# A change to a kernel

A Trainium2 kernel in Tile for eight cores. Each change is traced through the code before it is run; then its result is given, and at the end why.

## The inputs

From the reference program:

~~~python
kernel_name = 'mk_sandwich_d1_jaxref_r4_e4b3e1'
~~~

The reference program's inputs, by name, type and shape, before any split over the cores:

~~~text
L0_attn_x: bfloat16 [8, 512, 256]
L0_attn_W_qkv: bfloat16 [768, 256]
L0_attn_W_o: bfloat16 [256, 256]
L0_attn_W_LTM: bfloat16 [16, 16, 16]
L0_attn_V_gs: bfloat16 [16]
L0_attn_V_T0: bfloat16 [16]
L0_attn_beta_tau: bfloat16 [16]
L0_attn_beta_gm: bfloat16 [16]
L0_attn_C_ch: bfloat16 [16]
L0_attn_gamma: bfloat16 [16]
L0_attn_alpha_ppd: bfloat16 [1]
L0_attn_IC_threshold: bfloat16 [1]
L0_ffn_W_fc: bfloat16 [1024, 256]
L0_ffn_W_proj: bfloat16 [256, 1024]
~~~

## The kernel

This version passes the check below.

~~~python
import ml_dtypes
import numpy as np
from concourse import mybir
from concourse.replica_groups import CoreAddress, get_dma_mask_from_physical, logical_to_physical_core_id
F32, F16, BF16 = mybir.dt.float32, mybir.dt.float16, mybir.dt.bfloat16
ALU = mybir.AluOpType
ACT = mybir.ActivationFunctionType
EPS = 1e-5
SCALE = 256.0
def input_shard_spec():
    eight = ("core_a", "core_b", "hbm")
    return {"L0_attn_x": (eight, None, None), "L0_ffn_W_fc": (eight, None), "L0_ffn_W_proj": (None, eight)}
def _spike_thresholds(beta=0.9, threshold=1.0, steps=5):
    f = np.float32
    def count(y):
        mem, n = f(0), 0
        for _ in range(steps):
            reset = f(1.0) if mem - f(threshold) > 0 else f(0.0)
            mem = f(f(f(beta) * mem) + y) - f(reset * f(threshold))
            n += int(mem - f(threshold) > 0)
        return n
    res = []
    for k in range(1, steps + 1):
        lo, hi = f(0), f(4)
        while True:
            mid = f((np.float64(lo) + np.float64(hi)) / 2)
            if mid <= lo or mid >= hi:
                break
            if count(mid) >= k:
                hi = mid
            else:
                lo = mid
        res.append(float(lo))
    return res
def _constants():
    p = np.arange(128)
    eye = np.eye(128)
    blk = (p[:, None] // 16 == p[None, :] // 16).astype(np.float64)
    perm = np.zeros((128, 128))
    perm[p, (p % 16) * 8 + p // 16] = 1
    ind = (p[:, None] % 16 == np.arange(16)[None, :]).astype(np.float64)
    mh = (p[:, None] // 16 == np.arange(8)[None, :]).astype(np.float64)
    sel = np.zeros((128, 4, 128))
    for g in range(2):
        sel[g * 8 + p % 8, g, p] = 1
        sel[g * 8 + p // 16, 2 + g, p] = 1
    cb = np.concatenate([eye, eye - blk / 16, blk / 16, perm, ind, mh], 1)
    dl, h = np.meshgrid(np.arange(4), np.arange(8), indexing="ij")
    me = ((p[:, None, None] // 8 % 4 == dl) & (p[:, None, None] % 8 == h)).reshape(128, 32)
    ch = np.concatenate([eye, np.repeat(me, 16, axis=1), mh], 1)
    cen = (np.eye(256) - 1 / 256).reshape(2, 128, 256).transpose(1, 0, 2).reshape(128, 512)
    return (cb.astype(ml_dtypes.bfloat16), sel[:16].reshape(16, 512).astype(ml_dtypes.bfloat16),
            ch.astype(np.float16), cen.astype(np.float16))
def kernel(tc, ins, outs):
    nc = tc.nc
    x_in, out = ins["L0_attn_x"], outs[0]
    theta = _spike_thresholds()
    cb_np, sel_np, ch_np, cen_np = _constants()
    cb_d = nc.inline_tensor(cb_np, name="const_bf")
    sel_d = nc.inline_tensor(sel_np, name="const_sel")
    ch_d = nc.inline_tensor(ch_np, name="const_fp")
    cen_d = nc.inline_tensor(cen_np, name="const_cen")
    v, s, pe, gp = nc.vector, nc.scalar, nc.tensor, nc.gpsimd
    E = mybir.EngineType
    with (
        tc.sbuf_pool(name="res", bufs=1) as res,
        tc.sbuf_pool(name="wk", bufs=3) as wk,
        tc.sbuf_pool(name="w2", bufs=2) as w2,
        tc.sbuf_pool(name="w4", bufs=4) as w4,
    ):
      with (
        tc.psum_pool(name="pev", bufs=2) as pev,
        tc.psum_pool(name="pp", bufs=2) as pp,
        tc.psum_pool(name="ps", bufs=1) as ps,
        tc.psum_pool(name="py", bufs=1) as py,
      ):
        s.preload_act_table_set("natural_log_exp_and_others")
        def T(shape, dt, name):
            return res.tile(shape, dt, name=name)
        def bank(name="sm", dt=F32, shape=None):
            pool = {"sm": ps, "P": pp, "y": py, "ev": pev}[name]
            return pool.tile([128] + list(shape or [512]), dt, name=name)
        def ev():
            return pev.tile([128, 2, 512], F32, name="ev")
        zz = T([128, 512], BF16, "zz")
        v.memset(zz[:], 0.0)
        xb = T([128, 4, 256], BF16, "xb")
        xv = x_in[:, :, :].rearrange("o (c j) d -> c (o j) d", j=4)
        wqkv = T([128, 6, 256], BF16, "wqkv")
        wqv = ins["L0_attn_W_qkv"][:, :].rearrange("(b p) d -> p b d", p=128)
        cb = T([128, cb_np.shape[1]], BF16, "cb")
        selt = T([16, 512], BF16, "selt")
        ch = T([128, ch_np.shape[1]], F16, "ch")
        cen = T([128, 2, 256], F16, "cen")
        wn = T([128, 2, 16], BF16, "wn")
        pr = [T([16, 4], BF16, f"pr{i}") for i in range(2)]
        wo = T([128, 2, 256], BF16, "wo")
        wfl = T([128, 4, 128], BF16, "wfl")
        def param(eng, i):
            n = ["V_gs", "V_T0", "beta_tau", "C_ch", "beta_gm", "gamma", "alpha_ppd", "IC_threshold"][i]
            src = ins["L0_attn_" + n][:].rearrange("(h o) -> h o", o=1)
            eng.dma_start(out=pr[i // 4][:, i % 4 : i % 4 + 1], in_=src if i < 6 else src.broadcast_to([16, 1]))
        nc.sync.dma_start(out=xb[:, 0:2], in_=xv[:, 0:2])
        s.dma_start(out=xb[:, 2:4], in_=xv[:, 2:4])
        gp.dma_start(out=wn[:], in_=ins["L0_attn_W_LTM"][:, :, :].rearrange("(g h) d e -> (h d) g e", g=2))
        nc.sync.dma_start(out=wqkv[:, 2:6], in_=wqv[:, 2:6])
        param(gp, 2)
        param(s, 0)
        nc.sync.dma_start(out=cb[:], in_=cb_d[:, :])
        param(gp, 3)
        param(s, 1)
        nc.sync.dma_start(out=selt[:], in_=sel_d[:, :])
        nc.sync.dma_start(out=ch[:], in_=ch_d[:, :])
        param(gp, 4)
        param(gp, 5)
        nc.sync.dma_start(out=wqkv[:, 0:2], in_=wqv[:, 0:2])
        param(nc.sync, 6)
        param(nc.sync, 7)
        nc.sync.dma_start(out=wfl[:, 0:2], in_=ins["L0_ffn_W_fc"][:, :].rearrange("p (b d) -> p b d", b=2))
        nc.sync.dma_start(out=wfl[:, 2:4], in_=ins["L0_ffn_W_proj"][:, :].rearrange("(b p) d -> p b d", p=128))
        nc.sync.dma_start(out=wo[:], in_=ins["L0_attn_W_o"][:, :].rearrange("(b p) d -> p b d", p=128))
        nc.sync.dma_start(out=cen[:], in_=cen_d[:, :].rearrange("p (k d) -> p k d", k=2))
        identb, mcen, j16, permc, ind, mhb = (
            cb[:, 0:128], cb[:, 128:256], cb[:, 256:384], cb[:, 384:512], cb[:, 512:528], cb[:, 528:536])
        sel = selt[:].rearrange("p (q m) -> p q m", q=4)
        identh, mexp, mhh = ch[:, 0:128], ch[:, 128:640], ch[:, 640:648]
        XR = T([128, 4, 2, 4, 4, 4, 8], F16, "XR")
        S = T([128, 8, 514], F16, "S")
        rd = T([128, 4, 2, 16], F16, "rd")
        rp = T([128, 5, 2, 16], F32, "rp")
        rc4 = T([128, 2, 4, 4, 128], F32, "rc4")
        every = [T([128, 7, 256], BF16, f"every{j}") for j in range(4)]
        mine = [T([128, 256], BF16, f"mine{j}") for j in range(4)]
        wfp = T([128, 4, 128], F16, "wfp")
        wfT8 = T([128, 8, 512], F16, "wfT8")
        cc_ctx = tc.collective(replica_groups=[list(range(8))], shared_outs=[e[:] for e in every] + [wfT8[:]], sems=5)
        cc = cc_ctx.__enter__()
        order = tc.manual_schedule(engines={E.PE, E.DVE, E.Activation, E.Pool})
        order.__enter__()
        for e in every:
            gp.memset(e[:].rearrange("p r d -> p (r d)").bitcast(mybir.dt.uint32), 0)
        gp.memset(S[:, :, 0:1], 0.0)
        gp.memset(rd[:, 3], 1.0)
        gp.memset(rp[:, 0], 1.0)
        def rstd_of(var, name, n, eps=EPS, scale=1.0):
            t = w2.tile([128, n], F32, name="ln_" + name)
            s.activation(t[:], var, ACT.Ln, bias=eps, scale=scale)
            r = w2.tile([128, n], F32, name="rs_" + name)
            s.activation(r[:], t[:], ACT.Exp, scale=-0.5)
            return r
        def warm(n):
            w = ev()
            for _ in range(n):
                pe.matmul(w[:, 0], zz[:, 0:128], zz[:], start=True, stop=True)
        warm(9)
        st1 = T([128, 4, 6], F32, "st1")
        mv1 = T([128, 4, 2], F32, "mv1")
        rs1 = [None, None]
        for h in range(2):
            for j in (2 * h, 2 * h + 1):
                v.bn_stats(st1[:, j, :], xb[:, j, :])
            for j in (2 * h, 2 * h + 1):
                v.bn_aggr(mv1[:, j, :], st1[:, j, :])
            rs1[h] = rstd_of(mv1[:, 2 * h : 2 * h + 2, 1], "l1", 2)
        wqT = T([128, 2, 256], F16, "wqT")
        wkT = T([128, 2, 256], F16, "wkT")
        wvT = T([128, 2, 2, 16, 8], F16, "wvT")
        tk = bank(shape=[2, 256])
        for kt in range(2):
            for g in range(2):
                pe.matmul(tk[:, kt, g * 128 : (g + 1) * 128], wqkv[:, 2 + g, kt * 128 : (kt + 1) * 128], mcen, start=True, stop=True)
        s.copy(wkT[:], tk[:])
        bd = T([128, 2, 8, 16], BF16, "bd")
        for g in range(2):
            gp.tensor_tensor(
                bd[:, g], mhb.unsqueeze(2).broadcast_to([128, 8, 16]), wn[:, g].unsqueeze(1).broadcast_to([128, 8, 16]), op=ALU.mult)
        gp.memset(XR[:].rearrange("p j g q l m h -> p (j g q l m h)").bitcast(mybir.dt.uint32), 0)
        xn = T([128, 4, 256], F16, "xn")
        xnT = T([128, 2, 4, 128], F16, "xnT")
        tps = []
        for h in range(2):
            tps.append(bank("P", F16, [2, 2, 128]))
            for j in (2 * h, 2 * h + 1):
                v.tensor_scalar(xn[:, j, :], xb[:, j, :], mv1[:, j, 0:1], rs1[h][:, j % 2 : j % 2 + 1], op0=ALU.subtract, op1=ALU.mult)
                for kt in range(2):
                    pe.transpose(tps[h][:, kt, j % 2, :], xn[:, j, kt * 128 : (kt + 1) * 128], identh)
            s.copy(xnT[:, :, 2 * h : 2 * h + 2, :], tps[h][:])
            if h == 0:
                tv = bank("ev", BF16, [4, 128])
                for kt in range(2):
                    for g in range(2):
                        pe.transpose(tv[:, kt * 2 + g, :], wqkv[:, 4 + g, kt * 128 : (kt + 1) * 128], identb)
        s.copy(wvT[:].rearrange("p k g d h -> p (k g) d h"), tv[:].rearrange("p k (h d) -> p k d h", h=8))
        nm1 = T([128, 4], F32, "nm1")
        def per_head(dst, t):
            for i in range(4):
                pe.matmul(dst[:, i // 2, (i % 2) * 8 : (i % 2) * 8 + 4], sel[:, i, :], t[:], start=True, stop=True)
        pv_ps = bank(shape=[6, 16])
        pe.matmul(pv_ps[:, 0:2, :], permc, wn[:], start=True, stop=True)
        for g in range(2):
            pe.matmul(pv_ps[:, 2 + g, :], bd[:, g].rearrange("p h e -> p (h e)"), ind, start=True, stop=True)
        per_head(pv_ps[:, 4:6, :], pr[0])
        pvs = T([128, 6, 16], F32, "pvs")
        v.tensor_copy(pvs[:, 0:4], pv_ps[:, 0:4])
        v.tensor_copy(pvs[:, 4:6].rearrange("p a (b i) -> p a b i", i=8)[:, :, :, 0:4], pv_ps[:, 4:6].rearrange("p a (b i) -> p a b i", i=8)[:, :, :, 0:4])
        pv = pvs[:, 0:4, :]
        prm = pvs[:, 4:6, :].rearrange("p a (b i) -> p (a b) i", i=8)
        def project(lhs, t):
            for kt in range(2):
                pe.matmul(t, lhs(kt), xnT[:, kt].rearrange("p j c -> p (j c)"), start=kt == 0, stop=kt == 1)
        q16 = [T([128, 512], F16, f"q16_{g}") for g in range(2)]
        k16 = [T([128, 512], F16, f"k16_{g}") for g in range(2)]
        v16 = [T([128, 512], F16, f"v16_{g}") for g in range(2)]
        qz = [T([128, 4, 128], F16, f"qz_{g}") for g in range(2)]
        ksq = [T([128, 512], BF16, f"ksq_{g}") for g in range(2)]
        kps = [None, None]
        def k_proj(g):
            kps[g] = bank("y")
            project(lambda kt: wkT[:, kt, g * 128 : (g + 1) * 128], kps[g][:])
            s.activation(ksq[g][:], kps[g][:], ACT.Square)
        def v_proj(g, name):
            vp = bank(name)
            project(lambda kt: wvT[:, kt, g].rearrange("p d h -> p (d h)"), vp[:])
            return vp
        def q_proj(g, name):
            qp = bank(name)
            project(lambda kt: wqT[:, kt, g * 128 : (g + 1) * 128], qp[:])
            s.copy(q16[g][:], qp[:])
        def q_zero(g):
            gp.tensor_copy(qz[g][:].rearrange("p j c -> p (j c)"), q16[g][:])
            gp.memset(qz[g][:, :, 0:1], 0.0)
        def k_var(g, name):
            kv = bank(name)
            pe.matmul(kv[:], j16, ksq[g][:], start=True, stop=True)
            kl = w2.tile([128, 512], F32, name="kl")
            s.activation(kl[:], kv[:], ACT.Ln, bias=EPS)
            return kl
        def k_exp(kl):
            s.activation(kl[:], kl[:], ACT.Exp, scale=-0.5)
        def k_norm(g, kl):
            v.tensor_tensor(k16[g][:], kps[g][:], kl[:], op=ALU.mult)
        def b16(ap):
            return ap.broadcast_to([128, 4, 16])
        def b2(i):
            return prm[:, 2:4, i : i + 1].broadcast_to([128, 2, 16])
        def bb(i):
            return prb[:, :, i : i + 1].broadcast_to([128, 2, 16])
        k_proj(0)
        dv = T([128, 4, 1], F32, "dv")
        v.tensor_tensor(dv[:], prm[:, :, 0:1], prm[:, :, 1:2], op=ALU.subtract)
        V4 = T([128, 4, 16], F32, "V4")
        v.tensor_tensor(V4[:], pv, b16(dv[:]), op=ALU.add)
        ab = T([128, 4, 16], F32, "ab")
        v.scalar_tensor_tensor(ab[:], V4[:], -1.0, V4[:], op0=ALU.mult, op1=ALU.max)
        s.activation(ab[:], ab[:], ACT.Exp, scale=-1.0)
        s.activation(ab[:], ab[:], ACT.Ln, bias=1.0)
        nbt = T([128, 4, 1], F32, "nbt")
        v.reciprocal(nbt[:], prm[:, :, 3:4])
        v.scalar_tensor_tensor(nbt[:], prm[:, :, 2:3], -1.0, nbt[:], op0=ALU.mult, op1=ALU.mult)
        wB = T([128, 2, 16], F16, "wB")
        XW = T([128, 2, 16, 8], F16, "XW")
        gp.tensor_scalar(wB[:], pv[:, 2:4, :], SCALE, None, op0=ALU.mult)
        gp.tensor_tensor(
            XW[:].rearrange("p g d h -> p (g d) h"), wB[:].rearrange("p g d -> p (g d)").unsqueeze(2).broadcast_to([128, 32, 8]),
            mhh.unsqueeze(1).broadcast_to([128, 32, 8]), op=ALU.mult)
        gp.tensor_scalar(nm1[:], mv1[:, :, 0], -1.0, None, op0=ALU.mult)
        vp0 = v_proj(0, "P")
        tq = bank(dt=BF16, shape=[2, 256])
        for kt in range(2):
            for g in range(2):
                pe.transpose(tq[:, kt, g * 128 : (g + 1) * 128], wqkv[:, g, kt * 128 : (kt + 1) * 128], identb)
        v.tensor_copy(v16[0][:], vp0[:])
        v.tensor_copy(wqT[:], tq[:])
        kl0 = k_var(0, "P")
        sp = T([128, 4, 16], F32, "sp")
        v.scalar_tensor_tensor(sp[:], V4[:], 0.0, ab[:], op0=ALU.max, op1=ALU.add)
        lnr = T([128, 4, 16], F32, "lnr")
        v.tensor_tensor(lnr[:], sp[:], b16(nbt[:]), op=ALU.mult)
        for j in range(3):
            s.activation(rd[:, j], lnr[:, 0:2], ACT.Exp, scale=float(3 - j))
        k_exp(kl0)
        XE = T([128, 2, 4, 32, 16], F16, "XE")
        def build_xe(g, a, b):
            m = slice(a * 8, b * 8)
            n = (b - a) * 8
            v.tensor_tensor(
                XE[:, g, :, m],
                mexp.rearrange("p (m e) -> p m e", e=16)[:, m].unsqueeze(1).broadcast_to([128, 4, n, 16]),
                rd[:, :, g].unsqueeze(2).broadcast_to([128, 4, n, 16]),
                op=ALU.mult,
            )
        pb_ps = bank(shape=[2, 16])
        per_head(pb_ps, pr[1])
        prb = T([128, 2, 4], F32, "prb")
        v.tensor_copy(prb[:], pb_ps[:, 1].rearrange("p (b i) -> p b i", i=8)[:, :, 0:4])
        warm(3)
        sg = T([128, 2, 16], F32, "sg")
        v.tensor_tensor(sg[:], V4[:, 2:4], sp[:, 2:4], op=ALU.subtract)
        th = T([128, 2, 16], F32, "th")
        v.tensor_tensor(th[:], sp[:, 2:4], b2(2), op=ALU.mult)
        v.tensor_tensor(th[:], th[:], bb(3), op=ALU.subtract)
        build_xe(0, 0, 1)
        v.tensor_tensor(th[:], th[:], bb(2), op=ALU.mult)
        v.tensor_single_scalar(th[:], th[:], 30.0, op=ALU.min)
        s.activation(rp[:, 4], lnr[:, 2:4], ACT.Exp, scale=4.0)
        s.activation(sg[:], sg[:], ACT.Exp)
        s.activation(th[:], th[:], ACT.Exp, scale=2.0)
        for w in (1, 2, 3):
            s.activation(rp[:, w], lnr[:, 2:4], ACT.Exp, scale=float(w))
        def build_rc4(g, dl):
            src = rp[:, 4, g].rearrange("p (q l) -> p q l", l=4)[:, :, dl : dl + 1].broadcast_to([128, 4, 128])
            if g == 0:
                gp.tensor_copy(rc4[:, g, dl], src)
            else:
                s.copy(rc4[:, g, dl], src)
            gp.memset(rc4[:, g, dl, :, 0:1], 0.0)
        for dl in range(4):
            build_rc4(0, dl)
        k_norm(0, kl0)
        build_xe(0, 1, 4)
        y16 = [T([128, 512], F16, f"y16_{g}") for g in range(2)]
        ys, ves, Us, Gs, rs_, qks = [None] * 2, {}, {}, {}, {}, {}
        def expand(u):
            g, dl = divmod(u, 4)
            ves[u] = wk.tile([128, 4, 512], F16, name="ve")
            Us[u] = wk.tile([128, 4, 512], F16, name="U")
            for i in range(2):
                e = ev()
                for j in range(4):
                    for q in (2 * i, 2 * i + 1):
                        pe.matmul(
                            e[:, q % 2, j * 128 : (j + 1) * 128],
                            XE[q * 32 : (q + 1) * 32, g, j, dl * 8 : (dl + 1) * 8].rearrange("p h e -> p (h e)"),
                            v16[g][q * 32 : (q + 1) * 32, j * 128 : (j + 1) * 128],
                            start=True, stop=True)
                s.copy(ves[u][:, 2 * i : 2 * i + 2, :], e[:])
        def outer(u, i, eng):
            pair = slice(2 * i, 2 * i + 2)
            eng.tensor_tensor(
                Us[u][:, pair, :], ves[u][:, pair, :], k16[u // 4][:].unsqueeze(1).broadcast_to([128, 2, 512]), op=ALU.mult)
        def state_mm(u):
            P = bank("P")
            for j in range(4):
                pe.matmul(P[:].rearrange("p (q c) -> p q c", q=4), identh, Us[u][:, :, j * 128 : (j + 1) * 128], start=j == 0, stop=j == 3)
            return P
        def scan(u, P):
            g, dl = divmod(u, 4)
            v.tensor_tensor_scan(S[:, u, 1:513], rc4[:, g, dl].rearrange("p q c -> p (q c)"), P[:], 0.0, op0=ALU.mult, op1=ALU.add)
        def query(u):
            g = u // 4
            G = Gs[u] = wk.tile([128, 4, 4, 128], F16, name="G")
            v.tensor_tensor(
                G[:], S[:, u, 0:512].rearrange("p (q c) -> p q c", q=4).unsqueeze(2).broadcast_to([128, 4, 4, 128]),
                qz[g][:].unsqueeze(1).broadcast_to([128, 4, 4, 128]), op=ALU.mult)
        def lag_qk(g, l, eng):
            n = (4 - l) * 128
            qk = qks[g, l] = wk.tile([128, 512], F16, name="qk")
            eng.tensor_tensor(qk[:, 0:n], q16[g][:, l * 128 : 512], k16[g][:, 0:n], op=ALU.mult)
        def lag_z(g, l):
            n = (4 - l) * 128
            z = bank()
            pe.matmul(z[:, 0:n], XB[:, l, g].rearrange("p d h -> p (d h)"), qks[g, l][:, 0:n], start=True, stop=True)
            z16 = wk.tile([128, 512], F16, name="z16")
            s.copy(z16[:, 0:n], z[:, 0:n])
            rs_[g, l] = z16
        def lag_r(g, l):
            n = (4 - l) * 128
            r16 = wk.tile([128, 512], F16, name="r16")
            v.tensor_tensor(r16[:, 0:n], rs_[g, l][:, 0:n], v16[g][:, 0:n], op=ALU.mult)
            rs_[g, l] = r16
        def lag_acc(g, l):
            pe.matmul(ys[g][:, l * 128 : 512], identh, rs_[g, l][:, 0 : 512 - l * 128], start=False, stop=False, skip_group_check=True)
        def open_y(g):
            ys[g] = bank("y")
            pe.matmul(ys[g][:], XW[:, g].rearrange("p d h -> p (d h)"), q16[g][:], start=True, stop=False, skip_group_check=True)
        def readout(u):
            g, dl = divmod(u, 4)
            for j in range(4):
                for q in range(4):
                    pe.matmul(
                        ys[g][q * 32 : (q + 1) * 32, j * 128 : (j + 1) * 128],
                        XR[:, j, g, q, dl].rearrange("p m h -> p (m h)"),
                        Gs[u][:, q, j, :], start=False, stop=dl == 3, skip_group_check=True)
        expand(0)
        warm(3)
        q_proj(0, "P")
        q_zero(0)
        k_proj(1)
        expand(1)
        vp1 = v_proj(1, "sm")
        outer(0, 0, v)
        gb = T([128, 2, 1], F32, "gb")
        v.scalar_tensor_tensor(gb[:], prb[:, :, 0:1], SCALE, prb[:, :, 1:2], op0=ALU.mult, op1=ALU.mult)
        cf = T([128, 2, 16], F32, "cf")
        v.tensor_tensor(cf[:], sp[:, 2:4], sg[:], op=ALU.mult)
        v.tensor_scalar_add(th[:], th[:], 1.0)
        v.reciprocal(th[:], th[:])
        outer(0, 1, v)
        v.tensor_scalar(th[:], th[:], -2.0, 1.0, op0=ALU.mult, op1=ALU.add)
        v.tensor_tensor(cf[:], cf[:], gb[:].broadcast_to([128, 2, 16]), op=ALU.mult)
        v.tensor_tensor(cf[:], cf[:], th[:], op=ALU.mult)
        CR = T([128, 5, 2, 16], F32, "CR")
        v.tensor_tensor(CR[:], rp[:], cf[:].unsqueeze(1).broadcast_to([128, 5, 2, 16]), op=ALU.mult)
        XB = T([128, 4, 2, 16, 8], F16, "XB")
        gp.tensor_tensor(
            XB[:].rearrange("p l g d h -> p (l g d) h"),
            CR[:, 0:4].rearrange("p l g d -> p (l g d)").unsqueeze(2).broadcast_to([128, 128, 8]),
            mhh.unsqueeze(1).broadcast_to([128, 128, 8]), op=ALU.mult)
        def build_xr():
            v.tensor_tensor(
                XR[:].rearrange("p j g q l m h -> p (j g q) (l m) h")[:, :, 0:16:5, :],
                CR[:, 1:5].rearrange("p w g (q l) -> p (w g q) l", l=4).unsqueeze(3).broadcast_to([128, 32, 4, 8]),
                mhh.unsqueeze(1).unsqueeze(1).broadcast_to([128, 32, 4, 8]), op=ALU.mult)
        woT = T([128, 2, 256], F16, "woT")
        wop = T([128, 4, 16, 8], F16, "wop")
        def wo_t():
            to = bank(shape=[2, 256])
            for g in range(2):
                for b in range(2):
                    pe.matmul(to[:, g, :], wop[:, b * 2 + g].rearrange("p d h -> p (d h)"), cen[:, b, :], start=b == 0, stop=b == 1)
            s.copy(woT[:], to[:])
        def ffn_weights():
            tf = bank(dt=BF16, shape=[4, 128])
            for b in range(4):
                pe.transpose(tf[:, b, :], wfl[:, b, :], identb)
            s.copy(wfp[:], tf[:])
            inc = cc.remote_dma_broadcast_einops(
                wfT8[:], wfp[:].rearrange("p b f -> p (b f)"), remote_sem=cc.sems[4], repeat="R p f -> S p R f")
            cc.wait_inc(cc.sems[4], inc, acquire=[wfT8[:]])
        z_at = {1: [(0, 0)], 2: [(0, 1)], 3: [(0, 2), (0, 3)], 4: [(1, 0), (1, 3)], 5: [(1, 1), (1, 2)]}
        Ps = {0: state_mm(0)}
        s.copy(v16[1][:], vp1[:])
        expand(2)
        kl1 = k_var(1, "sm")
        outer(1, 0, v)
        for u in range(8):
            if u < 7:
                if u == 0:
                    outer(1, 1, v)
                Ps[u + 1] = state_mm(u + 1)
            if u > 0:
                for gl in z_at.get(u - 2, ()):
                    lag_acc(*gl)
            if u == 1:
                k_exp(kl1)
                k_norm(1, kl1)
            scan(u, Ps[u])
            if u == 0:
                build_xe(1, 0, 1)
            if u < 6:
                outer(u + 2, 0, gp)
                outer(u + 2, 1, v)
            for gl in z_at.get(u - 1, ()):
                lag_r(*gl)
            query(u)
            if u == 0:
                build_xr()
                build_xe(1, 1, 4)
            if u == 1:
                open_y(0)
            if 1 <= u <= 4:
                readout(u - 1)
            if u < 5:
                expand(u + 3)
            for gl in z_at.get(u, ()):
                lag_z(*gl)
            for gl in z_at.get(u + 1, ()):
                lag_qk(*gl, gp)
            if u == 0:
                q_proj(1, "sm")
            if u == 1:
                q_zero(1)
                ffn_weights()
            if 2 <= u < 6:
                build_rc4(1, u - 2)
            if u == 4:
                gp.tensor_copy(wop[:], wo[:].rearrange("p b (g h d) -> p (b g) d h", g=2, h=8))
            if u == 5:
                s.activation(y16[0][:], ys[0][:], ACT.Copy, scale=1.0 / SCALE)
                wo_t()
                open_y(1)
                readout(4)
            if u == 6:
                readout(5)
            if u == 7:
                readout(6)
        readout(7)
        for h in range(2):
            s.activation(y16[1][:, h * 256 : (h + 1) * 256], ys[1][:, h * 256 : (h + 1) * 256], ACT.Copy, scale=1.0 / SCALE)
        order.__exit__(None, None, None)
      with (
        tc.psum_pool(name="pa", bufs=4) as pa,
        tc.psum_pool(name="ph", bufs=2) as ph,
        tc.psum_pool(name="pb", bufs=2) as pb,
      ):
        order = tc.manual_schedule(engines={E.PE})
        order.__enter__()
        w8 = wfT8[:].rearrange("p r (b f) -> p r b f", b=4)
        st = [{} for _ in range(4)]
        def sumsq(src, name, bias=None):
            a = w4.tile([128, 1], F32, name="ss" + name)
            junk = w4.tile([128, 256], F16, name="junk")
            s.activation(junk[:], src, ACT.Square, bias=0.0 if bias is None else bias, accum_out=a[:])
            return a
        def t0(j):
            op = st[j]["op"] = pa.tile([128, 256], F32, name="pa")[:]
            for g in range(2):
                pe.matmul(op, y16[g][:, j * 128 : (j + 1) * 128], woT[:, g, :], start=g == 0, stop=g == 1)
            st[j]["rs"] = rstd_of(sumsq(op, "a")[:], f"a{j}", 1, scale=1 / 256)
        def t1(j):
            x2 = st[j]["x2"] = w4.tile([128, 256], F32, name="x2")
            v.scalar_tensor_tensor(x2[:], st[j]["op"], st[j]["rs"][:], xb[:, j, :], op0=ALU.mult, op1=ALU.add)
            st[j]["rsb"] = rstd_of(sumsq(x2[:], "b", nm1[:, j : j + 1])[:], f"b{j}", 1, scale=1 / 256)
        def t2(j):
            xf = w4.tile([128, 256], F16, name="xf")
            tp = pb.tile([128, 2, 128], F16, name="pb")
            v.tensor_scalar(xf[:], st[j]["x2"][:], mv1[:, j, 0:1], st[j]["rsb"][:], op0=ALU.subtract, op1=ALU.mult)
            for kt in range(2):
                pe.transpose(tp[:, kt, :], xf[:, kt * 128 : (kt + 1) * 128], identh)
            xfT = st[j]["xfT"] = w4.tile([128, 2, 128], F16, name="xfT")
            v.tensor_copy(xfT[:], tp[:])
        def t3(j):
            h16 = st[j]["h16"] = w4.tile([128, 8, 128], F16, name="h16")
            hr = w4.tile([128, 8, 128], F16, name="hr")
            for half in range(2):
                hp = ph.tile([128, 4, 128], F32, name="ph")
                sl = slice(4 * half, 4 * half + 4)
                for f in range(4):
                    for kt in range(2):
                        pe.matmul(hp[:, f, :], w8[:, 4 * half + f, kt, :], st[j]["xfT"][:, kt, :], start=kt == 0, stop=kt == 1)
                s.activation(hr[:, sl], hp[:], ACT.Relu)
                (v if half else gp).tensor_tensor(h16[:, sl], hr[:, sl], hr[:, sl], op=ALU.mult)
        def t4(j):
            yp = pb.tile([128, 2, 128], F32, name="pb")
            for dk in range(2):
                for n, f in enumerate((4, 5, 6, 7, 0, 1, 2, 3)):
                    pe.matmul(yp[:, dk, :], w8[:, f, 2 + dk, :], st[j]["h16"][:, f, :], start=n == 0, stop=n == 7)
            yf = st[j]["yf"] = w4.tile([128, 256], F16, name="yf")
            s.copy(yf[:], yp[:].rearrange("p k c -> p (k c)"))
        def t5(j):
            cnt = st[j]["cnt"] = pa.tile([128, 256], F32, name="pa")[:]
            cmp = w4.tile([128, 5, 256], F16, name="cmp")
            acc = w4.tile([128, 2, 256], F16, name="acc")
            def spike(k):
                v.tensor_single_scalar(cmp[:, k], st[j]["yf"][:], theta[k], op=ALU.is_gt)
            spike(0)
            spike(1)
            gp.tensor_tensor(acc[:, 0], cmp[:, 0], cmp[:, 1], op=ALU.add)
            spike(2)
            spike(3)
            spike(4)
            v.tensor_tensor(acc[:, 1], cmp[:, 2], cmp[:, 3], op=ALU.add)
            v.tensor_tensor(acc[:, 1], acc[:, 1], cmp[:, 4], op=ALU.add)
            for n in (1, 0):
                for dk in range(2):
                    pe.matmul(cnt, acc[:, n, dk * 128 : (dk + 1) * 128], cen[:, dk, :], start=n == 1 and dk == 0, stop=n == 0 and dk == 1)
        def t6(j):
            rsc = rstd_of(sumsq(st[j]["cnt"], "c")[:], f"c{j}", 1, eps=25.0 * EPS, scale=1 / 256)
            v.scalar_tensor_tensor(mine[j][:], st[j]["cnt"], rsc[:], st[j]["x2"][:], op0=ALU.mult, op1=ALU.add)
        for j in range(4):
            t0(j)
        w = ph.tile([128, 512], F32, name="ph")
        for _ in range(10):
            pe.matmul(w[:], zz[:, 0:128], zz[:], start=True, stop=True)
        for f, j in (
            (t1, 0), (t1, 1), (t2, 0), (t1, 2), (t2, 1), (t1, 3), (t3, 0), (t2, 2), (t3, 1), (t2, 3), (t4, 0), (t3, 2), (t4, 1),
            (t5, 0), (t3, 3), (t6, 0), (t4, 2), (t5, 1), (t6, 1), (t4, 3), (t5, 2), (t6, 2), (t5, 3), (t6, 3)):
            f(j)
        order.__exit__(None, None, None)
        for arm in tc.SwitchCoreId([E.Pool], n=128):
            rank = arm.logical % 8
            chip = [logical_to_physical_core_id(arm.logical - rank + r, arm // 128) for r in range(8)]
            masks = [get_dma_mask_from_physical(p, chip[0]) for p in chip]
            root = CoreAddress.from_physical(chip[0])
            for j in range(4):
                if rank:
                    cc.remote_dma(
                        every[j][:, rank - 1, :], mine[j][:], remote_sem=cc.sems[j],
                        pid=root.pnc, routing_id=root.rid, dma_engine_mask=masks[rank])
                else:
                    cc.wait_inc(cc.sems[j], sum(m.bit_count() for m in masks[1:]), acquire=[every[j][:]])
        cc_ctx.__exit__(None, None, None)
        ov = out[:, :, :].rearrange("r (c j) d -> c j r d", j=4)
        for j in range(4):
            s.dma_start(out=ov[:, j, 0], in_=mine[j][:])
            nc.sync.dma_start(out=ov[:, j, 1:8], in_=every[j][:])
~~~

## The check

Each version is built for the chip and then run in the instruction-level simulator with its race detector on. The run must end, and the outputs must be finite and agree with the reference within bounds. A version can fail by a data race, a semaphore race, a deadlock, NaN or inf, wrong values, a read of memory that it has not written, or a refusal by the build. The simulator fills memory that was never written with NaN and refuses most reads of bytes that still belong to an earlier tile. Tile gives a tile its slot at its first write; tiles of one tag take their slots in the order in which the code first writes them, while other ready work may be reordered; a deadlock over slots is found when the kernel is built.

## Change 1, to the kernel above

~~~diff
--- before.py
+++ after.py
@@ -137,8 +137,6 @@
         cc = cc_ctx.__enter__()
         order = tc.manual_schedule(engines={E.PE, E.DVE, E.Activation, E.Pool})
         order.__enter__()
-        for e in every:
-            gp.memset(e[:].rearrange("p r d -> p (r d)").bitcast(mybir.dt.uint32), 0)
         gp.memset(S[:, :, 0:1], 0.0)
         gp.memset(rd[:, 3], 1.0)
         gp.memset(rp[:, 0], 1.0)
@@ -557,6 +555,18 @@
         def t6(j):
             rsc = rstd_of(sumsq(st[j]["cnt"], "c")[:], f"c{j}", 1, eps=25.0 * EPS, scale=1 / 256)
             v.scalar_tensor_tensor(mine[j][:], st[j]["cnt"], rsc[:], st[j]["x2"][:], op0=ALU.mult, op1=ALU.add)
+        def send(j):
+            for arm in tc.SwitchCoreId([E.Pool], n=128):
+                rank = arm.logical % 8
+                chip = [logical_to_physical_core_id(arm.logical - rank + r, arm // 128) for r in range(8)]
+                masks = [get_dma_mask_from_physical(p, chip[0]) for p in chip]
+                root = CoreAddress.from_physical(chip[0])
+                if rank:
+                    cc.remote_dma(
+                        every[j][:, rank - 1, :], mine[j][:], remote_sem=cc.sems[j],
+                        pid=root.pnc, routing_id=root.rid, dma_engine_mask=masks[rank])
+                else:
+                    cc.wait_inc(cc.sems[j], sum(m.bit_count() for m in masks[1:]), acquire=[every[j][:]])
         for j in range(4):
             t0(j)
         w = ph.tile([128, 512], F32, name="ph")
@@ -566,19 +576,9 @@
             (t1, 0), (t1, 1), (t2, 0), (t1, 2), (t2, 1), (t1, 3), (t3, 0), (t2, 2), (t3, 1), (t2, 3), (t4, 0), (t3, 2), (t4, 1),
             (t5, 0), (t3, 3), (t6, 0), (t4, 2), (t5, 1), (t6, 1), (t4, 3), (t5, 2), (t6, 2), (t5, 3), (t6, 3)):
             f(j)
+            if f is t6:
+                send(j)
         order.__exit__(None, None, None)
-        for arm in tc.SwitchCoreId([E.Pool], n=128):
-            rank = arm.logical % 8
-            chip = [logical_to_physical_core_id(arm.logical - rank + r, arm // 128) for r in range(8)]
-            masks = [get_dma_mask_from_physical(p, chip[0]) for p in chip]
-            root = CoreAddress.from_physical(chip[0])
-            for j in range(4):
-                if rank:
-                    cc.remote_dma(
-                        every[j][:, rank - 1, :], mine[j][:], remote_sem=cc.sems[j],
-                        pid=root.pnc, routing_id=root.rid, dma_engine_mask=masks[rank])
-                else:
-                    cc.wait_inc(cc.sems[j], sum(m.bit_count() for m in masks[1:]), acquire=[every[j][:]])
         cc_ctx.__exit__(None, None, None)
         ov = out[:, :, :].rearrange("r (c j) d -> c j r d", j=4)
         for j in range(4):
~~~

### Trace

1. Hunks, in order.
 - Hunk 1 removes the loop `gp.memset(e[:].rearrange(...).bitcast(mybir.dt.uint32), 0)`: four Pool memsets, one per `every[j]`, each [128, 7, 256] bf16.
 - Hunk 2 adds `send(j)`, a `tc.SwitchCoreId([E.Pool], n=128)` with either one `cc.remote_dma` into `every[j][:, rank - 1, :]` or one `cc.wait_inc` on `cc.sems[j]`.
 - Hunk 3 calls `send(j)` after each `t6(j)`, inside the PE manual schedule, and removes the single switch that held all four j. No tag, pool or shape changes.

2. Hunk 1: who writes `every[j]` now? The old memset wrote 7*256*2 = 3584 bytes per partition on every core. The remaining references are `shared_outs=[e[:] for e in every] + [wfT8[:]]`, the `cc.remote_dma` target, the `acquire=[every[j][:]]` list, and the closing `nc.sync.dma_start(out=ov[:, j, 1:8], in_=every[j][:])`. Only `cc.remote_dma` moves bytes into the tile.

3. Which core's `every[j]` does that write reach? The address is `root = CoreAddress.from_physical(chip[0])`, with `pid=root.pnc, routing_id=root.rid`, so the target is the core with rank 0. Rank 1 fills slot 0, rank 4 fills slot 3 and rank 7 fills slot 6. On the root, slots 0 to 6 are all covered with [128, 256] each, so the root's 7*256 columns are complete. On ranks 1 to 7 nothing lands: no statement addresses them for `every`.

4. Do ranks 1 to 7 read it? The closing loop stands after `cc_ctx.__exit__` and outside any `SwitchCoreId` arm, so all eight cores execute it. For j = 0 on rank 3, the sync queue copies `every[0]`, 128 x 7 x 256 elements, to `ov[:, 0, 1:8]`. Its bytes were previously zeros from the memset. Now no instruction has written them on that core. The same holds for j = 1, 2, 3.

5. Could an earlier owner have left finite bytes there? `every{j}` comes from `res`, with `bufs=1` and a name of its own, opened at the head of the kernel, so no other tile shares the slot. The `shared_outs` list declares the tile as a collective destination and shows no fill value. The memory therefore still holds its unwritten state, which is NaN in the simulator. Rank 1's sync DMA is a read of never-written memory, and it carries NaN to that core's `out[1:8]`.

6. Does the broadcast help? `cc.remote_dma_broadcast_einops(wfT8[:], ...)` writes `wfT8` only, on `cc.sems[4]`. It touches no `every[j]`, so step 4's read remains open.

7. Hunk 1's other effect: did the memset order anything else? It was a Pool write traced after `cc.__enter__`, and on the root it had to precede the remote writes. With it gone, the root's first writer is the peers' DMA, so one write-after-write pair disappears. The next Pool instruction, `gp.memset(S[:, :, 0:1], 0.0)`, uses other bytes. No wait needed elsewhere hung on the removed instructions, since no printed line reads `every` before the end.

8. Hunk 2: semaphore values. Before, each `cc.sems[j]` received increments from ranks 1 to 7 and one wait for `sum(m.bit_count() for m in masks[1:])`. Now the same call is issued once per j, from the same formula, and j runs over 0, 1, 2, 3 exactly once because `f is t6` holds four times. `cc.sems[4]` belongs to the weights, and `sems=5` covers indices 0 to 4. No two transfers with different j share a semaphore, so the count for j = 0 cannot be met by j = 1.

9. Is `mine[j]` written before it is sent? `t6(j)` ends with `v.scalar_tensor_tensor(mine[j][:], ...)`, and `send(j)` is traced directly after it. Tile records a read of `mine[j]` in the send and orders it behind the Vector write. The later `s.dma_start(..., in_=mine[j][:])` only reads too.

10. Hunk 3: can Pool stall in a cycle? The sequence has t6(0) after t3(3), then t4(2), t5(1), t6(1), t4(3), t5(2), t6(2), t5(3), t6(3). On the root, Pool waits in `send(0)` before the `gp.tensor_tensor(acc[:, 0], ...)` of t5(1). The peers' sends for j = 0 need their own t6(0), whose Pool work, the add in t5(0) included, stands earlier. Peers take the `if rank:` arm, which shows no wait for a root value. For j = 3 the peers need their own t5(3), which again needs nothing that the root does after `send(0)`. The root is delayed, while the peers proceed, so no cycle follows.

11. Does PE order matter? `order = tc.manual_schedule(engines={E.PE})` covers PE only, and the arms contain no PE instruction. The PE work around a send, such as t5(1)'s matmuls into `cnt`, waits on Pool's `acc[:, 0]` by data. How `SwitchCoreId` behaves inside an open manual schedule is not printed, and the Trainium skill does not say; nothing is concluded from it.

12. Operand legality: source and destination in the send are both SBUF, [128, 256] bf16, exactly as in the removed block. Pool touches no PSUM there. SBUF totals do not change, since `send` allocates nothing.

13. Weighing. The moved sends close on their semaphore counts, their data order and the absence of a cycle. The removed fill does not close: on seven of eight cores the unconditional `in_=every[j][:]` reads bytes that neither the core nor a peer wrote. This is certain on every schedule. Non-finite output on those cores is the consequence, and the unwritten read comes first. The forecast is a failure by reading memory that was never written, with NaN in the outputs as its visible form.

Verdict before the run: it reads memory that it has not written, or goes out of bounds (chance of passing: 8 in 100).

### Result

The version read memory that it had not written, or went out of bounds.

~~~text
concourse.bass_interp.WorkerFailure: Worker process crashed during simulation: 2 (exit code 1), 3 (exit code 1), 4 (exit code 1), 7 (exit code 1), 8 (exit code 1)
Worker 2 raised RuntimeError: Attempt to read data for sbuf tensor every0_157 (id: 23) accessed memory that's uninitialized
(The other workers' errors are in this exception's `raised`, and on stderr.)
~~~

## Trying a fix

Steps 4 and 5 found this fault. Worker 2's message names `every0_157`, the `every[0]` of the closing `in_=every[j][:]`; the same gap stands at j = 1, 2, 3. A repair must supply local bytes before remote ones, so hunk 1's removed loop is the fault.

~~~diff
--- before.py
+++ after.py
@@ -138,4 +138,6 @@
         order = tc.manual_schedule(engines={E.PE, E.DVE, E.Activation, E.Pool})
         order.__enter__()
+        for e in every:
+            gp.memset(e[:].rearrange("p r d -> p (r d)").bitcast(mybir.dt.uint32), 0)
         gp.memset(S[:, :, 0:1], 0.0)
         gp.memset(rd[:, 3], 1.0)
~~~

All four tiles get zeros on every core before any read. On the root, the fills precede Pool's `bd`, PE reads `bd` before it transposes into `tf` for the `wfT8` broadcast, and each peer's `mine[j]` depends on that broadcast, so the remote writes stay behind the fills. The separate sends keep one semaphore per j, with the same counts. The remaining risk is a fault of the four interleaved switches that the unwritten read hid; it seems small. Chance of passing: 88 in 100.

The patched version passed the check.

The run confirms that the four early sends pass once the fill is back; the patched version was not run on a chip. The patch cures the fault, since the peers read defined zeros, and gives up hunk 1's saving of four Pool fills. "must supply local bytes before remote ones" is false: the root's seven slots are filled remotely, and ranks 1 to 7 receive none. A fill in the `if rank:` arm is another place, not run.

## Why change 1 failed

The rule, from the message: every byte that a DMA reads from an SBUF tile must first have been written in that core's memory, by the core itself or by a peer. Before the change the Pool memset met it on ranks 1 to 7, where no peer writes; on the root the remote writes alone cover the tile.

On a chip the peers would store leftover SBUF bytes in `out`. Whether anyone uses those peer slots is not printed, so harm there is unclear, and not run.

The trace in hindsight. Steps 3 and 4 decided it. Step 10 is false: "Pool waits in `send(0)`" and "The root is delayed". `cc.wait_inc` executes nothing by default and holds no engine; the root's later accesses to `every[j]` wait for the count. Its finding of no cycle stands. Step 5's "carries NaN to that core's `out[1:8]`" is false as well: the simulator refused the read, so the run ended there. Step 13 repeats the error in "Non-finite output on those cores is the consequence" and "with NaN in the outputs as its visible form": the visible form was the refused read.

Step 11 left open how `SwitchCoreId` behaves inside a manual schedule and concluded nothing from it. The patched version keeps the four early sends, which shows only that these four switches build and pass in simulation for this kernel, and agrees with steps 8 and 9 and with the absence of a cycle.

To carry over. When a change deletes the fill of a gather buffer, check every core that reads it: if remote writes land on the root alone but the final copy runs on all cores, the other cores still need the fill, or another write of those bytes before the copy.
